# A change to a kernel

A Trainium2 kernel in Tile. Each change is traced through the code before it is run; then its result is given, and at the end why.

## The reference

~~~python
import numpy as np
import jax
import jax.numpy as jnp
def _softmax(x, axis=-1):
    return jax.nn.softmax(x, axis=axis)
def _gelu(x):
    return jax.nn.gelu(x, approximate=True)
def _silu(x):
    return jax.nn.silu(x)
def _sigmoid(x):
    return jax.nn.sigmoid(x)
def _layernorm(x, axis=-1, eps=1e-05):
    m = jnp.mean(x, axis=axis, keepdims=True)
    v = jnp.var(x, axis=axis, keepdims=True)
    return (x - m) / jnp.sqrt(v + eps)
def _scatter_add(tgt, idx, src, axis=0):
    return tgt.at[idx].add(src)
def _segment_sum(src, seg, n):
    return jax.ops.segment_sum(src, seg, n)
kernel_name = 'mk_seq_preln_d1_jaxref_r2_91e817'
def setup_inputs(seed: int=0):
    np.random.seed(seed)
    _w = jnp.asarray
    def _L0_attn_setup():
        import jax, jax.numpy as jnp
        import numpy as np
        import math
        PHI = (1 + math.sqrt(5)) / 2
        TABLE_SIZE = 2048
        TWO_PI = 2.0 * math.pi
        _ang = np.arange(TABLE_SIZE, dtype=np.float32) * (TWO_PI / TABLE_SIZE)
        SIN_T = jnp.asarray(np.sin(_ang))
        COS_T = jnp.asarray(np.cos(_ang))
        def lookup_sin_cos(theta):
            pos = theta / TWO_PI % 1.0 * TABLE_SIZE
            i0f = jnp.floor(pos)
            frac = pos - i0f
            i0 = i0f.astype(jnp.int32) % TABLE_SIZE
            i1 = (i0 + 1) % TABLE_SIZE
            s = SIN_T[i0] * (1.0 - frac) + SIN_T[i1] * frac
            c = COS_T[i0] * (1.0 - frac) + COS_T[i1] * frac
            return (s, c)
        key = jax.random.key(seed)
        ks = jax.random.split(key, 8)
        B, S, D, H = (2, 1024, 512, 16)
        dh = D // H
        return {'x': jax.random.normal(ks[0], (B, S, D), dtype=jnp.float32), 'w_q': jax.random.normal(ks[1], (H, dh), dtype=jnp.float32) * 0.02, 'b_q': jnp.zeros((H, dh), jnp.float32), 'phi_q': jnp.full((H, dh), PHI, jnp.float32), 'w_k': jax.random.normal(ks[2], (H, dh), dtype=jnp.float32) * 0.02, 'b_k': jnp.zeros((H, dh), jnp.float32), 'phi_k': jnp.full((H, dh), PHI, jnp.float32), 'w_v': jax.random.normal(ks[3], (H, dh), dtype=jnp.float32) * 0.02, 'b_v': jnp.zeros((H, dh), jnp.float32), 'w_out': jax.random.normal(ks[4], (D,), dtype=jnp.float32) * 0.02, 'b_out': jnp.zeros((D,), jnp.float32)}
    _L0_attn_in = _L0_attn_setup()
    def _L0_ffn_setup():
        import jax, jax.numpy as jnp
        import numpy as np
        E = 8
        K = 2
        CAPACITY_FACTOR = 1.25
        key = jax.random.key(seed)
        ks = jax.random.split(key, 4)
        B, T, C, H = (8, 1024, 512, 2048)
        x = jax.random.normal(ks[0], (B, T, C), jnp.float32)
        Wr = jax.random.normal(ks[1], (C, E), jnp.float32) * 0.02
        br = jnp.zeros((E,), jnp.float32)
        W1 = jax.random.normal(ks[2], (E, C, H), jnp.float32) * 0.02
        b1 = jnp.zeros((E, H), jnp.float32)
        W2 = jax.random.normal(ks[3], (E, H, C), jnp.float32) * 0.02
        b2 = jnp.zeros((E, C), jnp.float32)
        return {'x': x, 'Wr': Wr, 'br': br, 'W1': W1, 'b1': b1, 'W2': W2, 'b2': b2}
    _L0_ffn_in = _L0_ffn_setup()
    _d = {'L0_attn_x': _L0_attn_in['x'], 'L0_attn_w_q': _L0_attn_in['w_q'], 'L0_attn_b_q': _L0_attn_in['b_q'], 'L0_attn_phi_q': _L0_attn_in['phi_q'], 'L0_attn_w_k': _L0_attn_in['w_k'], 'L0_attn_b_k': _L0_attn_in['b_k'], 'L0_attn_phi_k': _L0_attn_in['phi_k'], 'L0_attn_w_v': _L0_attn_in['w_v'], 'L0_attn_b_v': _L0_attn_in['b_v'], 'L0_attn_w_out': _L0_attn_in['w_out'], 'L0_attn_b_out': _L0_attn_in['b_out'], 'L0_ffn_Wr': _L0_ffn_in['Wr'], 'L0_ffn_br': _L0_ffn_in['br'], 'L0_ffn_W1': _L0_ffn_in['W1'], 'L0_ffn_b1': _L0_ffn_in['b1'], 'L0_ffn_W2': _L0_ffn_in['W2'], 'L0_ffn_b2': _L0_ffn_in['b2']}
    _x0 = _d['L0_attn_x']
    _d['L0_attn_x'] = jax.random.normal(jax.random.fold_in(jax.random.key(seed), 1), (8, 1024, 512), dtype=_x0.dtype)
    del _x0
    return _d
def reference(L0_attn_x, L0_attn_w_q, L0_attn_b_q, L0_attn_phi_q, L0_attn_w_k, L0_attn_b_k, L0_attn_phi_k, L0_attn_w_v, L0_attn_b_v, L0_attn_w_out, L0_attn_b_out, L0_ffn_Wr, L0_ffn_br, L0_ffn_W1, L0_ffn_b1, L0_ffn_W2, L0_ffn_b2):
    def _L0_attn_ref(x, w_q, b_q, phi_q, w_k, b_k, phi_k, w_v, b_v, w_out, b_out):
        import jax, jax.numpy as jnp
        import numpy as np
        import math
        PHI = (1 + math.sqrt(5)) / 2
        TABLE_SIZE = 2048
        TWO_PI = 2.0 * math.pi
        _ang = np.arange(TABLE_SIZE, dtype=np.float32) * (TWO_PI / TABLE_SIZE)
        SIN_T = jnp.asarray(np.sin(_ang))
        COS_T = jnp.asarray(np.cos(_ang))
        def lookup_sin_cos(theta):
            pos = theta / TWO_PI % 1.0 * TABLE_SIZE
            i0f = jnp.floor(pos)
            frac = pos - i0f
            i0 = i0f.astype(jnp.int32) % TABLE_SIZE
            i1 = (i0 + 1) % TABLE_SIZE
            s = SIN_T[i0] * (1.0 - frac) + SIN_T[i1] * frac
            c = COS_T[i0] * (1.0 - frac) + COS_T[i1] * frac
            return (s, c)
        B, S, D = x.shape
        H, dh = w_q.shape
        scale = math.sqrt(2 * dh)
        t = jnp.arange(S, dtype=x.dtype).reshape(1, S, 1, 1)
        xh = x.reshape(B, S, H, dh)
        theta_q = xh / (1.0 + jnp.abs(w_q)) + b_q + t * phi_q
        sin_q, cos_q = lookup_sin_cos(theta_q)
        Q = jnp.concatenate([cos_q, sin_q], axis=-1)
        theta_k = xh / (1.0 + jnp.abs(w_k)) + b_k + t * phi_k
        sin_k, cos_k = lookup_sin_cos(theta_k)
        K = jnp.concatenate([cos_k, sin_k], axis=-1)
        theta_v = xh / (1.0 + jnp.abs(w_v)) + b_v
        sin_v, cos_v = lookup_sin_cos(theta_v)
        V = cos_v + sin_v
        scores = jnp.einsum('bqhd,bkhd->bhqk', Q, K) / scale
        causal = jnp.triu(jnp.ones((S, S), dtype=bool), k=1)
        scores = jnp.where(causal, -jnp.inf, scores)
        attn = jax.nn.softmax(scores, axis=-1)
        out = jnp.einsum('bhqk,bkhd->bqhd', attn, V).reshape(B, S, D)
        theta_out = out / (1.0 + jnp.abs(w_out)) + b_out
        sin_o, cos_o = lookup_sin_cos(theta_out)
        return cos_o + sin_o
    def _L0_ffn_ref(x, Wr, br, W1, b1, W2, b2):
        import jax, jax.numpy as jnp
        import numpy as np
        E = 8
        K = 2
        CAPACITY_FACTOR = 1.25
        B, T, C = x.shape
        cap = max(1, int(T / E * CAPACITY_FACTOR))
        probs = jax.nn.softmax(x @ Wr + br, axis=-1)
        topk_p, topk_e = jax.lax.top_k(probs, K)
        e_flat = topk_e.reshape(B, T * K)
        p_flat = topk_p.reshape(B, T * K)
        oh = jax.nn.one_hot(e_flat, E, dtype=jnp.int32)
        pos_all = jnp.cumsum(oh, axis=1) - oh
        pos = jnp.take_along_axis(pos_all, e_flat[:, :, None], axis=2)[:, :, 0]
        keep = pos < cap
        b_idx = jnp.arange(B)[:, None]
        flat_idx = (e_flat * B + b_idx) * cap + jnp.minimum(pos, cap - 1)
        x_rep = jnp.broadcast_to(x[:, :, None, :], (B, T, K, C)).reshape(B, T * K, C)
        buf = jnp.zeros((E * B * cap, C), x.dtype).at[flat_idx.reshape(-1)].add((x_rep * keep[:, :, None].astype(x.dtype)).reshape(-1, C))
        buf = buf.reshape(E, B * cap, C)
        h = jax.nn.relu(jnp.einsum('enc,ech->enh', buf, W1) + b1[:, None, :])
        y = jnp.einsum('enh,ehc->enc', h, W2) + b2[:, None, :]
        y_tok = y.reshape(E * B * cap, C)[flat_idx.reshape(-1)].reshape(B, T * K, C)
        y_tok = y_tok * (p_flat * keep.astype(x.dtype))[:, :, None]
        return y_tok.reshape(B, T, K, C).sum(axis=2)
    x = L0_attn_x
    x = x + _L0_attn_ref(_layernorm(x, axis=-1), L0_attn_w_q, L0_attn_b_q, L0_attn_phi_q, L0_attn_w_k, L0_attn_b_k, L0_attn_phi_k, L0_attn_w_v, L0_attn_b_v, L0_attn_w_out, L0_attn_b_out)
    x = x + _L0_ffn_ref(_layernorm(x, axis=-1), L0_ffn_Wr, L0_ffn_br, L0_ffn_W1, L0_ffn_b1, L0_ffn_W2, L0_ffn_b2)
    return x
~~~

## The kernel

This version passes the check below. Parts that the changes do not touch are left out, as marked.

~~~python
import math
from contextlib import ExitStack
import numpy as np
import concourse.bass as bass
import concourse.tile as tile
from concourse import mybir
from concourse.masks import make_identity
from concourse._compat import with_exitstack
F32 = mybir.dt.float32
I32 = mybir.dt.int32
BF16 = mybir.dt.bfloat16
AF = mybir.ActivationFunctionType
ALU = mybir.AluOpType
AX = mybir.AxisListType
PSUM = bass.MemoryType.PSUM
DRAM = bass.MemoryType.DRAM
P = 128
B, S, D = 8, 1024, 512
H, DH = 16, 32
NT = B * S
NTT = S // P
NCH = D // P
HPC = P // DH
E, HID, TOPK = 8, 2048, 2
CAP = int(S / E * 1.25)
SLOTS = B * CAP
JR = SLOTS // P
NSLOT = E * SLOTS
NHC = HID // P
EPS = 1e-5
TABLE = 2048
STEP = 2.0 * math.pi / TABLE
PER_RAD = TABLE / (2.0 * math.pi)
FINE = 2.0**16
FRACTION = 0xFFFF
TURN_SHIFT = 5
STEP_ACT = float(np.nextafter(np.float32(math.pi / 2.0**31), np.float32(0)))
COS_HALF = math.cos(STEP / 2)
LIFT = 2.0 / (2.0 * math.tan(STEP / 2)) ** 2
UNIT = COS_HALF / LIFT
SUM_SHIFT = TABLE / 8
# ... lines 42 to 47 stand in the diff
    ctx: ExitStack,
    tc: tile.TileContext,
    x,
    w_q,
    b_q,
    phi_q,
    w_k,
    b_k,
    phi_k,
    w_v,
    b_v,
    w_out,
    b_out,
    Wr,
    br,
    W1,
    b1,
    W2,
    b2,
    out,
):
    nc = tc.nc
    const = ctx.enter_context(tc.tile_pool(name="const", bufs=1))
    dram = ctx.enter_context(tc.tile_pool(name="dram", bufs=1, space=DRAM))
# ... lines 72 to 77 stand in the diff
    nc.vector.memset(quarter_c, math.pi / 2)
    split_c = const.tile([P, 1], F32, name="split_c")
# ... lines 80 to 87 stand in the diff
    nc.gpsimd.affine_select(
        out=before,
        in_=ones,
        compare_op=ALU.is_gt,
        fill=0.0,
        base=0,
        pattern=[[1, P]],
        channel_multiplier=-1,
    )
    future = const.tile([P, P], BF16, name="future")
    nc.vector.memset(future, 0.0)
    nc.gpsimd.affine_select(
        out=future,
        in_=future,
        compare_op=ALU.is_ge,
        fill=FUTURE,
        base=0,
# ... lines 105 to 115 stand in the diff
        allow_small_or_imprecise_dtypes=True,
    )
    e_row_low = const.tile([P, E], F32, name="e_row_low")
    nc.vector.tensor_scalar(e_row_low, e_row, float(E), None, ALU.subtract)
    dropped = const.tile([P, NTT, TOPK], F32, name="dropped")
    nc.gpsimd.iota(
# ... lines 122 to 129 stand in the diff
    vecs = const.tile([P, 6 * NCH], F32, name="vecs")
    inv_qk = const.tile([P, 2 * NCH], F32, name="inv_qk")
    def magnitude(t):
        nc.vector.scalar_tensor_tensor(t, t, -1.0, t, ALU.mult, ALU.max)
        nc.vector.tensor_scalar(t, t, 1.0, None, ALU.add)
        nc.vector.reciprocal(t, t)
    def wrap(t, spare):
        nc.vector.tensor_scalar(spare, t, ROUNDT, ROUNDT, ALU.add, ALU.subtract)
        nc.vector.tensor_tensor(t, t, spare, ALU.subtract)
    inv_v = const.tile([P, D], F32, name="inv_v")
    nc.sync.dma_start(inv_v, w_v.rearrange("h d -> (h d)").partition_broadcast(P))
    bias_v = const.tile([P, D], F32, name="bias_v")
    nc.sync.dma_start(bias_v, b_v.rearrange("h d -> (h d)").partition_broadcast(P))
    bias_o = const.tile([P, D], F32, name="bias_o")
    nc.sync.dma_start(bias_o, b_out.partition_broadcast(P))
    inv_o = const.tile([P, H // 2], F32, name="inv_o")
# ... lines 146 to 152 left out
    with tc.tile_pool(name="setup", bufs=1) as setup, tc.tile_pool(
        name="setup_ps", bufs=1, space=PSUM
    ) as setup_ps:
        vec_in = setup.tile([6 * NCH, P], F32, name="vec_in")
        for i, v in enumerate((w_q, w_k, b_q, b_k, phi_q, phi_k)):
            nc.sync.dma_start(
                vec_in[i * NCH : (i + 1) * NCH, :], v.rearrange("(c h) d -> c (h d)", h=HPC)
            )
        b1_in = setup.tile([E * NHC, P], F32, name="b1_in")
        nc.sync.dma_start(b1_in, b1.rearrange("e (c p) -> (e c) p", p=P))
        ps = setup_ps.tile([P, 6 * NCH], F32, name="ps_vec")
        nc.tensor.transpose(ps, vec_in, ident[: 6 * NCH, : 6 * NCH])
        nc.vector.tensor_copy(vecs, ps)
        ps = setup_ps.tile([P, P], F32, name="ps_b1")
        nc.tensor.transpose(ps, b1_in, ident)
        nc.vector.tensor_copy(b1_t, ps)
        wqk = vecs[:, : 2 * NCH]
        nc.vector.tensor_copy(inv_qk, wqk)
        magnitude(inv_qk)
        nc.vector.tensor_scalar(inv_qk, inv_qk, UNITS, None, ALU.mult)
        spare = setup.tile([P, D], F32, name="spare")
        magnitude(inv_v)
        nc.vector.tensor_scalar(inv_v, inv_v, UNITS, None, ALU.mult)
        for t in (bias_v, bias_o):
            nc.vector.tensor_scalar(t, t, UNITS, SUM_SHIFT * FINE, ALU.mult, ALU.add)
            wrap(t, spare)
        zero = setup.tile([P, D], F32, name="zero")
# ... lines 180 to 182 left out
        empty = setup.tile([P, E, JR, 2], I32, name="empty")
        nc.vector.memset(empty, 0)
        nc.gpsimd.iota(
            empty[:, :, :, 0], pattern=[[0, E], [0, JR]], base=NT, channel_multiplier=1
        )
        nc.sync.dma_start(
            slot_d[:NSLOT, :].rearrange("(e p j) c -> p e (j c)", e=E, p=P),
            empty.rearrange("p e j c -> p e (j c)"),
        )
    with ExitStack() as actx:
        actx.enter_context(
# ... lines 194 to 200 stand in the diff
        qkp = pool("qkp", 3)
        vp = pool("vp", 1)
        ep = pool("ep", 1)
        avp = pool("avp", 2)
        small = pool("small", 2)
        row2 = pool("row2", 2)
        ps_sc = pool("ps_sc", 2, space=PSUM)
        ps_av = pool("ps_av", 2, space=PSUM)
        ps_tr = pool("ps_tr", 2, space=PSUM)
        v_tiles = []
        for i in range(2):
            vt = vp.tile([P, NTT, HPC, 2 * DH], F32, name=f"v_{i}", tag=f"v_{i}")
            nc.vector.memset(vt[:, :, :, DH:], 0.0)
# ... lines 214 to 233 stand in the diff
                nc.sync.dma_start(
                    xt[:, 4 * h : 4 * h + 4, :], token_tiles(x[b])[:, 4 * h : 4 * h + 4, :]
                )
            st = small.tile([P, NTT, NCH, nc.vector.BN_STATS_DIM], F32, name="st_mid")
            mid_tiles[b] = (xt, st)
        def layernorm1(b, h):
            xt = xn_tiles[b][h]
            mv = small.tile([P, 4, nc.vector.BN_AGGR_DIM], F32, name="mv1")
            for t in range(4):
                st = small.tile([P, nc.vector.BN_STATS_DIM], F32, name="st")
# ... lines 244 to 249 stand in the diff
                    ALU.subtract, ALU.mult,
                )
        def split(p, r):
            nc.vector.tensor_scalar(r, p, TURN_SHIFT, None, ALU.logical_shift_left)
            nc.vector.tensor_scalar(p, p, FRACTION, None, ALU.bitwise_and)
        def square(f):
            nc.scalar.activation(f.bitcast(F32), f, AF.Square, bias=split_c, scale=1.0 / FINE)
        def sine(r):
            nc.scalar.activation(r.bitcast(F32), r, AF.Sin, scale=STEP_ACT)
        def times(out, f, s):
            nc.vector.scalar_tensor_tensor(out, f.bitcast(F32), LIFT, s, ALU.add, ALU.mult)
        bases = {}
        def load_base(n):
            b, c = divmod(n, NCH)
# ... lines 264 to 273 stand in the diff
            else:
                nc.sync.dma_start(p, base_d[c])
            bases[n] = p
        def qk_pre(n):
            b, c = divmod(n, NCH)
            base = bases.pop(n)
            p = qkt.tile([P, 2, S], I32, name="qk_f")
            r = qkt.tile([P, 2, S], I32, name="qk_r")
            for h in range(2):
                ps = ps_tr.tile([P, 4, P], F32, name="ps_t")
                for t in range(4):
                    nc.tensor.transpose(
                        ps[:, t, :], xn_tiles[b][h][:, t, c * P : (c + 1) * P], ident
                    )
                for i in range(2):
                    cols = (slice(None), i, slice(512 * h, 512 * (h + 1)))
                    nc.vector.scalar_tensor_tensor(
                        p[cols], ps.rearrange("p t q -> p (t q)"),
                        inv_qk[:, i * NCH + c : i * NCH + c + 1], base[cols], ALU.mult, ALU.add,
                    )
            split(p, r)
# ... lines 295 to 304 stand in the diff
            sine(r)
        def qk_post(st):
            c, f, s = st[0], st[1], st[2].bitcast(F32)
            times(c, f, c)
            times(s, f, s)
            pairs = []
            for pr in range(2):
                t = qkp.tile([P, 2, S], F32, name="qk")
                for a in range(2):
                    src = slice((2 * pr + a) * DH, (2 * pr + a + 1) * DH)
                    nc.sync.dma_start(t[a * 64 : a * 64 + DH, :, :], c[src, :, :])
                    nc.sync.dma_start(t[a * 64 + DH : a * 64 + 2 * DH, :, :], s[src, :, :])
                pairs.append(t)
            return pairs
        def by_token(t):
            return t.rearrange("p (t f) -> p t f", f=P)
        def along(row, c, n=NTT):
            return row[:, c * P : (c + 1) * P].unsqueeze(1).to_broadcast([P, n, P])
        def v_pre(n):
            b, c = divmod(n, NCH)
            t = trig.tile([P, S], F32, name="v_p", bufs=1)
            p = t.bitcast(I32)
            r = trig.tile([P, S], I32, name="t_r")
            for h in range(2):
                nc.vector.tensor_tensor(
                    by_token(t)[:, 4 * h : 4 * h + 4, :],
                    xn_tiles[b][h][:, :, c * P : (c + 1) * P], along(inv_v, c, 4), ALU.mult,
                )
            nc.vector.tensor_tensor(by_token(p), by_token(t), along(bias_v, c), ALU.add)
            split(p, r)
            return p, r
# ... lines 336 to 339 left out
        def o_pre(n, pos):
            c = n % NCH
            p = pos.bitcast(I32)
            r = trig.tile([P, S], I32, name="t_r")
            nc.vector.tensor_tensor(by_token(p), by_token(pos), along(bias_o, c), ALU.add)
            split(p, r)
            return p, r
        def o_post(n, st):
            f, s = st[0], st[1].bitcast(F32)
            b, ch = divmod(n, NCH)
            times(s, f, s)
            xt, stats = mid_tiles[b]
            xs = xt[:, :, ch * P : (ch + 1) * P]
            nc.vector.scalar_tensor_tensor(xs, by_token(s), SUM_UNIT, xs, ALU.mult, ALU.add)
            for t in range(NTT):
                nc.vector.bn_stats(stats[:, t, ch, :], xt[:, t, ch * P : (ch + 1) * P])
# ... lines 356 to 359 left out
        def scores(pair, h):
            es = []
            for kb, (q0, w) in enumerate(blocks(h)):
                ps = ps_sc.tile([P, 2, 512], F32, name="ps_s")
                own = kb >= 4 * h
                for a in range(2):
                    r = slice(a * 64, (a + 1) * 64)
                    nc.tensor.matmul(
                        ps[:, a, :w], lhsT=pair[r, 1, kb * P : (kb + 1) * P],
                        rhs=pair[r, 0, q0 : q0 + w], start=True, stop=not own,
                    )
                if own:
                    for a in range(2):
                        nc.tensor.matmul(
                            ps[:, a, :P], lhsT=ident_b, rhs=future, start=False, stop=True
                        )
                e = ep.tile([P, 2, w], F32, name=f"e_{w}", bufs=6 if w == 512 else 2)
                nc.scalar.activation(
                    e, ps[:, :, :w], AF.Exp, scale=UNIT * UNIT / math.sqrt(2 * DH)
                )
                es.append(e)
                yield es
        def attend(n, pr, h, es):
            vt = v_tiles[n % 2]
            av = ps_av.tile([P, 512], F32, name="av")
            for kb, (q0, w) in enumerate(blocks(h)):
                if kb:
                    yield
                for a in range(2):
                    nc.tensor.matmul(
                        av[a * 64 : (a + 1) * 64, q0 - 512 * h :], lhsT=vt[:, kb, 2 * pr + a, :],
                        rhs=es[kb][:, a, :], start=(kb == 0), stop=(kb == 4 * h + 3),
                    )
            av_sb = avp.tile([P, 512], F32, name="av_sb")
# ... lines 394 to 400 stand in the diff
                    try:
                        got = next(gens[i])
# ... lines 403 to 410 stand in the diff
                nc.tensor.transpose(ps[:, t, :], av_sb[:, t * P : (t + 1) * P], ident)
            av = ps.rearrange("p t (a f) -> p t a f", a=2)
            rec = small.tile([P, 4, 2, 1], F32, name="rec")
            nc.vector.reciprocal(rec, av[:, :, :, DH : DH + 1])
            dst = p.rearrange("p (t a d) -> p t a d", a=HPC, d=DH)
            nc.vector.tensor_tensor(
                dst[:, 4 * h : 4 * h + 4, 2 * pr : 2 * pr + 2, :], av[:, :, :, :DH],
                rec.to_broadcast([P, 4, 2, DH]), ALU.mult,
            )
        scatters = []
        def scatter_some(k):
            for _ in range(min(k, len(scatters))):
                idx, src = scatters.pop(0)
                nc.gpsimd.indirect_dma_start(
                    out=slot_d, out_offset=bass.IndirectOffsetOnAxis(ap=idx, axis=0),
                    in_=src, in_offset=None,
                )
        def router(b):
            xt, stats = mid_tiles[b]
            nc.sync.dma_start(token_tiles(out[b * S : (b + 1) * S, :]), xt)
            mv = small.tile([P, NTT, nc.vector.BN_AGGR_DIM], F32, name="mv")
            for t in range(NTT):
                nc.vector.bn_aggr(mv[:, t, :], stats[:, t, :, :].rearrange("p c s -> p (c s)"))
            rstd = inverse_root(mv[:, :, 1], "rstd")
# ... lines 435 to 466 stand in the diff
            def t2(name):
                return small.tile([P, NTT], F32, name=name)
            def each(t):
                return t.unsqueeze(2).to_broadcast([P, NTT, E])
            def every(t):
                return t.unsqueeze(1).to_broadcast([P, NTT, E])
# ... lines 473 to 478 stand in the diff
            TT(prob, prob, each(top), ALU.mult)
            gate = small.tile([P, NTT, TOPK], F32, name="gate")
            exp_id = small.tile([P, NTT, TOPK], F32, name="exp_id")
            hot = []
            for k in range(TOPK):
                nc.vector.tensor_reduce(gate[:, :, k], prob, AX.X, ALU.max)
                TT(tmp, prob, each(gate[:, :, k]), ALU.is_equal)
                STT(tmp, tmp, -float(E), every(e_row), ALU.mult, ALU.add)
                nc.vector.tensor_reduce(exp_id[:, :, k], tmp, AX.X, ALU.min)
                oh = t3(f"hot_{k}")
                TT(oh, every(e_row_low), each(exp_id[:, :, k]), ALU.is_equal)
                if k + 1 < TOPK:
                    STT(prob, oh, -2.0, prob, ALU.mult, ALU.add)
                hot.append(oh)
            mask, prior = t3("mask"), t3("prior")
            TT(mask, hot[0], hot[1], ALU.add)
# ... lines 495 to 502 stand in the diff
            nc.tensor.matmul(flat(place), lhsT=ones, rhs=flat(prior), start=False, stop=True)
            spot = small.tile([P, NTT, TOPK], F32, name="spot")
            for k in range(TOPK):
                TT(tmp, hot[k], place, ALU.mult)
                nc.vector.tensor_reduce(spot[:, :, k], tmp, AX.X, ALU.add)
            keep = small.tile([P, NTT, TOPK], F32, name="keep")
            nc.vector.tensor_scalar(keep, spot, float(CAP), None, ALU.is_lt)
            STT(spot, exp_id, float(SLOTS), spot, ALU.mult, ALU.add)
            STT(spot, spot, float(E * SLOTS + b * CAP), dropped, ALU.add, ALU.subtract)
            TT(spot, spot, keep, ALU.mult)
            TT(spot, spot, dropped, ALU.add)
            slot = small.tile([P, NTT, TOPK], I32, name="slot")
            nc.vector.tensor_copy(slot, spot)
            meta = small.tile([P, NTT, TOPK, 2], I32, name="meta")
            nc.gpsimd.iota(
                meta[:, :, :, 0], pattern=[[P, NTT], [0, TOPK]], base=b * S, channel_multiplier=1
            )
            nc.vector.tensor_copy(meta[:, :, :, 1].bitcast(F32), gate)
            for t in range(NTT):
                for k in range(TOPK):
# ... lines 523 to 611 stand in the diff
        hp = pool("hp", 24)
        xep = pool("xep", 2)
        gp = pool("gp", 4)
        yp = pool("yp", 3)
        bp = pool("bp", 2)
        mp = pool("mp", 1)
        ps_h = pool("ps_h", 3, space=PSUM)
        ps_y = pool("ps_y", 3, space=PSUM)
        ps_x = pool("ps_x", 2, space=PSUM)
        meta = mp.tile([P, E, JR, 2], I32, name="slots")
        nc.sync.dma_start(
            meta.rearrange("p e j c -> p e (j c)"),
            slot_d[:NSLOT, :].rearrange("(e p j) c -> p e (j c)", e=E, p=P),
        )
        NQ = 4
        HQ = HID // NQ
        weights = {}
        def load_weights(e):
            w1s, w2s = [], []
            b2_b = bp.tile([P, D], F32, name="b2_b")
            nc.sync.dma_start(b2_b, b2[e].partition_broadcast(P))
            for q in range(NQ):
                t = wp.tile([P, NCH, HQ], F32, name="w1")
# ... lines 635 to 637 left out
                w1s.append(t)
            for q in range(NQ):
                t = wp.tile([P, HQ // P, D], F32, name="w2")
# ... lines 641 to 643 left out
                w2s.append(t)
            weights[e] = (w1s, w2s, b2_b)
        chunks = []
        for e in range(E):
            for j0 in range(0, JR, 4):
                chunks.append((e, j0, min(4, JR - j0)))
        def gather(e, j0, nj):
            rows_ = []
            for j in range(j0, j0 + nj):
                xg = gp.tile([P, D], F32, name="xg")
# ... lines 654 to 657 left out
                rows_.append(xg)
            return rows_
        def turn(rows_):
            xe = xep.tile([P, NCH, 4 * P], F32, name="xe")
            for jl, xg in enumerate(rows_):
                ps = ps_x.tile([P, NCH, P], F32, name="ps_g")
                for c in range(NCH):
                    nc.tensor.transpose(ps[:, c, :], xg[:, c * P : (c + 1) * P], ident)
                nc.vector.tensor_copy(xe[:, :, jl * P : (jl + 1) * P], ps)
# ... lines 667 to 669 left out
        for i, (e, j0, nj) in enumerate(chunks):
# ... lines 671 to 675 left out
            if j0 == 0 and e + 1 < E:
                load_weights(e + 1)
            hs = []
            for hc in range(NHC):
                ps = ps_h.tile([P, 4 * P], F32, name="ps_hid")
                for c in range(NCH):
                    nc.tensor.matmul(
                        ps[:, :nn],
                        lhsT=w1s[hc // NQ][:, c, (hc % NQ) * P : (hc % NQ + 1) * P],
                        rhs=xe[:, c, :nn], start=(c == 0), stop=(c == NCH - 1),
                    )
                ht = hp.tile([P, 4 * P], F32, name="hid")
                nc.scalar.activation(
                    ht[:, :nn], ps[:, :nn], AF.Relu, bias=b1_t[:, e * NHC + hc : e * NHC + hc + 1]
                )
                hs.append(ht)
            for jl in range(nj):
                ps = ps_y.tile([P, D], F32, name="ps_out")
                for hc in range(NHC):
                    nc.tensor.matmul(
                        ps, lhsT=hs[hc][:, jl * P : (jl + 1) * P], rhs=w2s[hc // NQ][:, hc % NQ, :],
                        start=(hc == 0), stop=(hc == NHC - 1),
                    )
                yt = yp.tile([P, D], F32, name="y")
                nc.vector.tensor_tensor(yt, ps, b2_b, ALU.add)
                nc.vector.tensor_scalar(
                    yt, yt, meta[:, e, j0 + jl, 1:2].bitcast(F32), None, ALU.mult
                )
                nc.gpsimd.indirect_dma_start(
                    out=out,
                    out_offset=bass.IndirectOffsetOnAxis(ap=meta[:, e, j0 + jl, 0:1], axis=0),
                    in_=yt, in_offset=None, compute_op=ALU.add,
# ... lines 708 to 713 left out
def kernel(**inputs):
# ... lines 715 to 717 left out
    from concourse import mybir as _mybir
    from concourse.bass_utils import run_bass_kernel_spmd as _run
    nc = _bacc.Bacc("TRN2", target_bir_lowering=False, num_devices=1)
    arrays, args = {}, []
    for name in _INS:
        a = _np.ascontiguousarray(inputs[name])
        arrays[f"in_{name}_dram"] = a
        args.append(
            nc.dram_tensor(
                f"in_{name}_dram", a.shape, _mybir.dt.from_np(a.dtype), kind="ExternalInput"
            ).ap()
        )
    args.append(nc.dram_tensor("out_0_dram", (NT + P, D), F32, kind="ExternalOutput").ap())
# ... lines 731 to 733 left out
    return r.results[0]["out_0_dram"][:NT].reshape(B, S, D)
~~~

## The check

Each version is built for the chip and then run in the instruction-level simulator with its race detector on. The run must end, and the outputs must be finite and agree with the reference within bounds. A version can fail by a data race, a semaphore race, a deadlock, NaN or inf, wrong values, a read of memory that it has not written, or a refusal by the build. The simulator fills memory that was never written with NaN and refuses most reads of bytes that still belong to an earlier tile. Tile gives a tile its slot at its first write; tiles of one tag take their slots in the order in which the code first writes them, while other ready work may be reordered; a deadlock over slots is found when the kernel is built. The race detector takes semaphore waits and drains, with what follows from them, as order. Queue order serves between TensorE's matmuls and transposes, except in the row-tile case below; on another engine it does not order a compute instruction's write after an earlier compute instruction's read, whatever the distance. It also counts as data races, when nothing orders them, two engines on one PSUM bank and 32-partition quadrant, reads included; two matmuls from different row tiles of one tiling mode into one bank and quadrant; and two Pool instructions in which different Q7 cores both read or both write the same 16 partitions, the cores being counted from each operand's start partition. A wait on an engine's compute instruction covers its earlier compute instructions. Most reads of SBUF or PSUM bytes last written under another tensor's name are refused, padding included.

## Change 1, to the kernel above

~~~diff
--- before.py
+++ after.py
@@ -42,6 +42,7 @@
 SUM_UNIT = math.sqrt(2.0) * UNIT
 UNITS = PER_RAD * FINE
 ROUNDT = 1.5 * 2.0**23 * TABLE * FINE
+ROOT_GUESS = float(0x5F3759DF)
 FUTURE = -1.0e15
 @with_exitstack
 def preln_attn_moe_kernel(
@@ -72,6 +73,19 @@
     xn2_d = dram.tile([NT + P, D], F32, name="xn2_d")
     slot_d = dram.tile([NSLOT + S * TOPK, 2], I32, name="slot_d")
     base_d = dram.tile([NCH, P, 2, S], F32, name="base_d")
+    xctx = ExitStack()
+    xnp = xctx.enter_context(tc.tile_pool(name="xnp", bufs=4))
+    xn_tiles = {}
+    def token_tiles(dram_rows):
+        return dram_rows.rearrange("(t p) d -> p t d", p=P)
+    def load_x(b):
+        halves = []
+        for h in range(2):
+            xt = xnp.tile([P, 4, D], F32, name="xn")
+            nc.sync.dma_start(xt, token_tiles(x[b])[:, 4 * h : 4 * h + 4, :])
+            halves.append(xt)
+        xn_tiles[b] = halves
+    load_x(0)
     ident = const.tile([P, P], F32, name="ident")
     make_identity(nc, ident)
     quarter_c = const.tile([P, 1], F32, name="quarter_c")
@@ -80,8 +94,6 @@
     nc.vector.memset(split_c, -0.5)
     ident_b = const.tile([P, P], BF16, name="ident_b")
     nc.vector.tensor_copy(ident_b, ident)
-    neg_half = const.tile([P, NTT], F32, name="neg_half")
-    nc.vector.memset(neg_half, -0.5)
     ones = const.tile([P, P], F32, name="ones")
     nc.vector.memset(ones, 1.0)
     before = const.tile([P, P], F32, name="before")
@@ -105,11 +117,6 @@
         pattern=[[1, P]],
         channel_multiplier=-1,
     )
-    time_row = const.tile([P, S], F32, name="time_row")
-    nc.gpsimd.iota(
-        time_row, pattern=[[1, S]], base=0, channel_multiplier=0,
-        allow_small_or_imprecise_dtypes=True,
-    )
     e_row = const.tile([P, E], F32, name="e_row")
     nc.gpsimd.iota(
         e_row, pattern=[[1, E]], base=0, channel_multiplier=0,
@@ -122,8 +129,13 @@
         dropped, pattern=[[P * TOPK, NTT], [1, TOPK]], base=NSLOT, channel_multiplier=TOPK,
         allow_small_or_imprecise_dtypes=True,
     )
-    wr_sb = const.tile([P, NCH, E], F32, name="wr_sb")
-    nc.sync.dma_start(wr_sb, Wr.rearrange("(c p) e -> p c e", p=P))
+    wr_sb = const.tile([P, NCH, 32], F32, name="wr_sb")
+    nc.vector.memset(wr_sb, 0.0)
+    nc.sync.dma_start(wr_sb[:, :, :E], Wr.rearrange("(c p) e -> p c e", p=P))
+    gather_e = const.tile([P, E], F32, name="gather_e")
+    nc.vector.tensor_reduce(
+        gather_e, ident.rearrange("p (c k) -> p k c", k=32)[:, :E, :], AX.X, ALU.add
+    )
     br_b = const.tile([P, E], F32, name="br_b")
     nc.sync.dma_start(br_b, br.partition_broadcast(P))
     b1_t = const.tile([P, E * NHC], F32, name="b1_t")
@@ -194,7 +206,6 @@
             tc.manual_schedule(engines={mybir.EngineType.Activation, mybir.EngineType.PE})
         )
         pool = lambda name, bufs, **kw: actx.enter_context(tc.tile_pool(name=name, bufs=bufs, **kw))
-        xnp = pool("xnp", 4)
         xmp = pool("xmp", 1)
         qkt = pool("qkt", 1)
         trig = pool("trig", 2)
@@ -214,20 +225,21 @@
             nc.vector.memset(vt[:, :, :, DH : DH + 1], 1.0 / (SUM_UNIT * UNITS))
             v_tiles.append(vt)
         def inverse_root(var, name):
-            rstd = small.tile([P, var.shape[1]], F32, name=name)
-            nc.vector.tensor_scalar(rstd, var, EPS, None, ALU.add)
-            nc.gpsimd.tensor_tensor(rstd, rstd, neg_half[:, : var.shape[1]], ALU.pow)
-            return rstd
-        xn_tiles, mid_tiles = {}, {}
-        def token_tiles(dram_rows):
-            return dram_rows.rearrange("(t p) d -> p t d", p=P)
-        def load_x(b):
-            halves = []
-            for h in range(2):
-                xt = xnp.tile([P, 4, D], F32, name="xn")
-                nc.sync.dma_start(xt, token_tiles(x[b])[:, 4 * h : 4 * h + 4, :])
-                halves.append(xt)
-            xn_tiles[b] = halves
+            n = var.shape[1]
+            v = small.tile([P, n], F32, name=f"{name}_v")
+            y = small.tile([P, n], F32, name=name)
+            t = small.tile([P, n], F32, name=f"{name}_t")
+            nc.vector.tensor_scalar(v, var, EPS, None, ALU.add)
+            nc.vector.tensor_scalar(
+                y.bitcast(I32), v.bitcast(I32), -0.5, ROOT_GUESS, ALU.mult, ALU.add
+            )
+            nc.vector.tensor_scalar(v, v, -0.5, None, ALU.mult)
+            for _ in range(4):
+                nc.vector.tensor_tensor(t, y, y, ALU.mult)
+                nc.vector.tensor_tensor(t, t, v, ALU.mult)
+                nc.vector.scalar_tensor_tensor(y, t, 1.5, y, ALU.add, ALU.mult)
+            return y
+        mid_tiles = {}
         def load_mid(b):
             xt = xmp.tile([P, NTT, D], F32, name="x_mid")
             for h in range(2):
@@ -244,6 +256,17 @@
                 nc.vector.bn_stats(st, xt[:, t, :])
                 nc.vector.bn_aggr(mv[:, t, :], st)
             rstd = inverse_root(mv[:, :, 1], "rstd1")
+            if b == 0:
+                off = small.tile([P, 4], F32, name="off1", bufs=1)
+                nc.vector.scalar_tensor_tensor(
+                    off, mv[:, :, 0], -1.0, rstd, ALU.mult, ALU.mult
+                )
+                for t in range(4):
+                    nc.scalar.activation(
+                        xt[:, t, :], xt[:, t, :], AF.Identity, bias=off[:, t : t + 1],
+                        scale=rstd[:, t : t + 1],
+                    )
+                return
             for t in range(4):
                 nc.vector.tensor_scalar(
                     xt[:, t, :], xt[:, t, :], mv[:, t, 0:1], rstd[:, t : t + 1],
@@ -264,10 +287,14 @@
             p = qkt.tile([P, 2, S], F32, name="qk_base")
             if b == 0:
                 r = qkt.tile([P, 2, S], F32, name="qk_c")
+                nc.gpsimd.iota(
+                    p, pattern=[[0, 2], [1, S]], base=0, channel_multiplier=0,
+                    allow_small_or_imprecise_dtypes=True,
+                )
                 for i in range(2):
                     phi = vecs[:, (4 + i) * NCH + c : (4 + i) * NCH + c + 1]
                     bias = vecs[:, (2 + i) * NCH + c : (2 + i) * NCH + c + 1]
-                    nc.vector.tensor_scalar(p[:, i, :], time_row, phi, bias, ALU.mult, ALU.add)
+                    nc.vector.tensor_scalar(p[:, i, :], p[:, i, :], phi, bias, ALU.mult, ALU.add)
                 nc.vector.tensor_scalar(p, p, UNITS, None, ALU.mult)
                 wrap(p, r)
                 nc.sync.dma_start(base_d[c], p)
@@ -295,10 +322,13 @@
             return p, r
         def qk_abs(st):
             f, r = st
-            square(f)
             c = qkt.tile([P, 2, S], F32, name="qk_c")
-            nc.scalar.activation(c, r, AF.Abs)
-            return c, f, r
+            for i in range(2):
+                nc.scalar.activation(c[:, i, :], r[:, i, :], AF.Abs)
+                yield c, f, r
+            for i in range(2):
+                square(f[:, i, :])
+                yield c, f, r
         def qk_sin(st):
             c, f, r = st
             nc.scalar.activation(c, c, AF.Sin, bias=quarter_c, scale=-STEP_ACT)
@@ -394,7 +424,7 @@
             q = 2 * (n % NCH) + pr
             nc.vector.tensor_scalar(av_sb, av, inv_o[:, q : q + 1], None, ALU.mult)
             yield av_sb
-        def run(*gens, aside=iter(())):
+        def run(*gens, aside=()):
             last, live = [None] * len(gens), list(range(len(gens)))
             while live:
                 for i in list(live):
@@ -403,8 +433,14 @@
                         last[i] = got if got is not None else last[i]
                     except StopIteration:
                         live.remove(i)
-                next(aside, None)
+                for g in aside:
+                    next(g, None)
             return last
+        def rest(gen):
+            got = None
+            for got in gen:
+                pass
+            return got
         def turn(pr, h, av_sb, p):
             ps = ps_tr.tile([P, 4, P], F32, name="ps_t")
             for t in range(4):
@@ -435,32 +471,60 @@
             prob = small.tile([P, NTT, E], F32, name="prob")
             TT = nc.vector.tensor_tensor
             STT = nc.vector.scalar_tensor_tensor
-            def logits(t, xT):
-                lg = ps_tr.tile([P, E], F32, name="ps_t")
-                for c in range(NCH):
-                    nc.tensor.matmul(
-                        lg, lhsT=xT[:, c, :], rhs=wr_sb[:, c, :],
-                        start=(c == 0), stop=(c == NCH - 1),
-                    )
-                TT(prob[:, t, :], lg, br_b, ALU.add)
-            before_ = None
-            for t in range(NTT):
+            def rows(t):
                 xn = row2.tile([P, D], F32, name="xn2")
                 nc.vector.tensor_scalar(
                     xn, xt[:, t, :], mv[:, t, 0:1], rstd[:, t : t + 1], ALU.subtract, ALU.mult
                 )
                 r0 = b * S + t * P
                 nc.sync.dma_start(xn2_d[r0 : r0 + P, :], xn)
+                return xn
+            def features(xn, xT, i):
                 ps = ps_tr.tile([P, NCH, P], F32, name="ps_t")
                 for c in range(NCH):
                     nc.tensor.transpose(ps[:, c, :], xn[:, c * P : (c + 1) * P], ident)
-                xT = row2.tile([P, NCH, P], F32, name="xT")
-                nc.scalar.copy(xT, ps)
-                if before_ is not None:
-                    logits(*before_)
-                before_ = (t, xT)
+                nc.vector.tensor_copy(xT[:, :, i * P : (i + 1) * P], ps)
+            def parts(xT):
+                ps = ps_tr.tile([P, 2 * P], F32, name="ps_t")
+                for c in range(NCH):
+                    nc.tensor.matmul(
+                        ps[32 * c : 32 * (c + 1), :], lhsT=wr_sb[:, c, :], rhs=xT[:, c, :],
+                        start=True, stop=True, tile_position=(0, 32 * c),
+                    )
+                lg = row2.tile([P, 2 * P], F32, name="lg", bufs=1)
+                nc.vector.tensor_copy(lg, ps)
+                return lg
+            def whole(g, lg):
+                ps = ps_tr.tile([P, 2, E], F32, name="ps_t")
+                for i in range(2):
+                    nc.tensor.matmul(
+                        ps[:, i, :], lhsT=lg[:, i * P : (i + 1) * P], rhs=gather_e,
+                        start=True, stop=True,
+                    )
+                TT(
+                    prob[:, 2 * g : 2 * g + 2, :], ps,
+                    br_b.unsqueeze(1).to_broadcast([P, 2, E]), ALU.add,
+                )
+            ahead = rows(0)
+            yield
+            lg, xT_ = None, None
+            for g in range(NTT // 2):
+                if g:
+                    lg = parts(xT_)
+                xT_ = row2.tile([P, NCH, 2 * P], F32, name="xT", bufs=1)
+                for i in range(2):
+                    xn = ahead
+                    if 2 * g + i + 1 < NTT:
+                        ahead = rows(2 * g + i + 1)
+                    features(xn, xT_, i)
+                    if i == 0:
+                        yield
+                if g:
+                    whole(g - 1, lg)
                 yield
-            logits(*before_)
+            lg = parts(xT_)
+            yield
+            whole(NTT // 2 - 1, lg)
             yield
             def t3(name):
                 return small.tile([P, NTT, E], F32, name=name)
@@ -473,6 +537,7 @@
             top, tmp = t2("top"), t3("tmp")
             nc.vector.tensor_reduce(top, prob, AX.X, ALU.max)
             TT(prob, prob, each(top), ALU.subtract)
+            yield
             nc.scalar.activation(prob, prob, AF.Exp)
             nc.vector.tensor_reduce(top, prob, AX.X, ALU.add)
             nc.vector.reciprocal(top, top)
@@ -495,8 +560,7 @@
             nc.vector.memset(prior[:, 0, :], 0.0)
             for t in range(1, NTT):
                 TT(prior[:, t, :], prior[:, t - 1, :], mask[:, t - 1, :], ALU.add)
-            for _ in range(6):
-                yield
+            yield
             place = ps_tr.tile([P, NTT, E], F32, name="ps_t")
             flat = lambda t: t.rearrange("p t e -> p (t e)")
             nc.tensor.matmul(flat(place), lhsT=before, rhs=flat(mask), start=True, stop=False)
@@ -523,89 +587,104 @@
                     scatters.append((slot[:, t, k : k + 1], meta[:, t, k, :]))
             yield
         NCK = B * NCH
-        load_x(0)
+        load_base(0)
         for h in range(2):
             layernorm1(0, h)
-        load_base(0)
-        load_mid(0)
-        qk_st, v_st = qk_pre(0), v_pre(0)
-        qk_st = qk_abs(qk_st)
+        qk_st = rest(qk_abs(qk_pre(0)))
         qk_sin(qk_st)
+        pairs = qk_post(qk_st)
+        v_st = v_pre(0)
         sine(v_st[1])
         square(v_st[0])
-        pairs = qk_post(qk_st)
         v_post(0, v_st)
         load_base(1)
-        qk_st, v_st = qk_pre(1), v_pre(1)
-        load_base(2)
+        load_mid(0)
         last = None
         route = iter(())
+        def keep(box, gen):
+            for box[0] in gen:
+                yield
+        def after(wait, gen):
+            yield from wait
+            while next(gen, True) is None:
+                yield
         for n in range(NCK + 1):
             live, more, late = n < NCK, n + 1 < NCK, last is not None
             b, c = divmod(n, NCH)
-            scatter_some(4)
             if live:
                 pos_n = trig.tile([P, S], F32, name="o_p")
                 (e00,) = run(scores(pairs[0], 0))
+            if n == 0:
+                qk_st, v_st = qk_pre(1), v_pre(1)
+                load_base(2)
             if late:
                 e11, av10, pos = last
                 turn(1, 0, av10, pos)
+            if more:
+                places = [None]
+                asides = [keep(places, qk_abs(qk_st)), route]
+            else:
+                asides = [route]
             if live:
                 av11, e01 = run(
                     attend(n - 1, 1, 1, e11) if late else iter(()), scores(pairs[0], 1),
-                    aside=route,
-                )
-                for _ in route:
-                    pass
-                if c == 1 and b > 0:
-                    load_mid(b)
+                    aside=asides,
+                )
             else:
                 (av11,) = run(attend(n - 1, 1, 1, e11))
             if more:
-                qk_st = qk_abs(qk_st)
+                rest(asides[0])
+                qk_st = places[0]
                 square(v_st[0])
+            if c == 1 and b > 0:
+                load_mid(b)
             if live:
                 (av00,) = run(attend(n, 0, 0, e00))
             if late:
                 turn(1, 1, av11, pos)
                 o_st = o_pre(n - 1, pos)
-            scatter_some(4)
             if more:
                 qk_sin(qk_st)
                 sine(v_st[1])
             if late:
-                square(o_st[0])
                 sine(o_st[1])
             if more:
                 next_pairs = qk_post(qk_st)
                 v_post(n + 1, v_st)
-            if late:
-                o_post(n - 1, o_st)
             if live:
                 (av01,) = run(attend(n, 0, 1, e01))
                 turn(0, 0, av00, pos_n)
+                (e10,) = run(scores(pairs[1], 0))
+            if late:
+                square(o_st[0])
+                o_post(n - 1, o_st)
             if late and c == 0:
                 route = router(b - 1)
             if not live:
-                run(route)
+                rest(route)
                 break
-            scatter_some(4)
-            (e10,) = run(scores(pairs[1], 0))
             if n + 2 < NCK:
                 qk_st = qk_pre(n + 2)
                 v_st = v_pre(n + 2)
             if n + 3 < NCK:
                 load_base(n + 3)
             turn(0, 1, av01, pos_n)
-            e11, av10 = run(scores(pairs[1], 1), attend(n, 1, 0, e10), aside=route)
-            if c in (0, 1) and b + 1 < B:
-                if c == 0:
-                    load_x(b + 1)
-                layernorm1(b + 1, c)
-            scatter_some(4)
+            wait = iter(range(5)) if late and c == 0 else iter(())
+            e11, av10 = run(
+                scores(pairs[1], 1), attend(n, 1, 0, e10), aside=[after(wait, route)]
+            )
+            if c == 1:
+                rest(route)
+            scatter_some(len(scatters))
+            if c == 0 and b + 1 < B:
+                load_x(b + 1)
+            if c == 1 and b + 1 < B:
+                for h in range(2):
+                    layernorm1(b + 1, h)
             last = (e11, av10, pos_n)
             pairs = next_pairs if more else None
         scatter_some(len(scatters))
+    xctx.close()
     with ExitStack() as fctx:
         pool = lambda name, bufs, **kw: fctx.enter_context(tc.tile_pool(name=name, bufs=bufs, **kw))
         wp = pool("wp", 6)
~~~

### Trace

1. The hunks, in diff order.
 - `ROOT_GUESS` constant.
 - `xnp`, `load_x`, `token_tiles` hoisted; `load_x(0)` is issued before setup.
 - `neg_half` and `time_row` removed.
 - `wr_sb` widened to [P,4,32] and zeroed; new `gather_e` [P,8].
 - `inverse_root` moves from a Pool `pow` to a VectorE bit guess plus four steps, adding small tags `_v`, `_t`.
 - `layernorm1` for b == 0 runs on ScalarE, with tag `off1`.
 - `load_base` fills `p` by iota.
 - `qk_abs` becomes a generator.
 - `run` takes several asides; `rest` is new.
 - Router: logits in pairs of token tiles through `parts`/`whole`, tags `xT`, `lg` with bufs=1, PSUM tag `ps_t`.
 - Main loop reordered: `load_mid`, `o_post`, `square`, scatters, `layernorm1`. `xctx.close()` follows `actx`.

2. Hoisted pool. `xnp` opens before setup and closes after `actx` and before `fctx`, so the nesting stays last-in first-out. It holds 4 × 8 KiB either way. Later growth: `lg` 1 KiB, `wr_sb` 384 B, `gather_e` 32 B and a few 32-byte small tags; against that, `time_row` frees 4 KiB. `xT` is 1 × 4 KiB where it was 2 × 2 KiB. The sum shrinks.

3. Removed names. `neg_half` was read in the old `inverse_root`, `time_row` in the old `load_base`; both reads are replaced. No other printed line uses them.

4. `inverse_root`. The bits of v, about 1.06e9, are read as int32, converted, multiplied by -0.5 and added to 1597463007. The Trainium skill states that VectorE computes in fp32 and converts integers. Rounding there costs on the order of 128 units of 2^23, which only disturbs a guess already a few percent off. Then `v` becomes -0.5v, and y(1.5 - 0.5·v·y²) runs four times: 3.4e-2, 2e-3, 5e-6, then fp32 rounding. The value is right. `v`, `y`, `t` are all written before being read.

5. ScalarE layernorm. `off` is -mean·rstd and the activation gives x·rstd + off. Scale and bias are [128,1] pointers, which ACTIVATE takes. `off1` has one slot; the h=1 write follows the four h=0 reads, none of which needs anything later.

6. `load_base`. The iota covers [P,2,S] with pattern `[[0, 2], [1, S]]`, so both halves get 0..1023, then `p[:, i, :]` is scaled in place. `qk_base` has one slot: base 1 is read by `qk_pre(1)` before `load_base(2)`, and `qk_pre(n + 2)` precedes `load_base(n + 3)`. Its scratch `qk_c` also has one slot. In trip 0, `load_base(2)` comes before the aside that allocates c, and `load_base(3)` after `qk_post`. No overlap is left.

7. `qk_abs`. Each Abs reads `r[:, i, :]` and writes half of c; the two squares follow. `keep` stores the tuple in `places[0]`. Four yields fit in the nine rounds of step 9, and `rest(asides[0])` drains it before `qk_st = places[0]`. Sine in place on r comes only in `qk_sin`, after both Abs. Before the loop, `rest(qk_abs(...))` returns the last tuple.

8. Router algebra. `wr_sb[:, c, :]` is [128,32] and xT[:, c, :] is [128,256], so output is [32,256] at partitions 32c: 1 KiB in one bank. Could four matmuls into one bank conflict? They share rows 0–127 and differ by column tile; the Trainium skill says column tiles may use one bank on disjoint partitions, and `has_written` clears per quadrant. `tile_position=(0, 32 * c)` matches the output start. `gather_e[p,e]` sums ident[p, 32c+e], which is 1 where p mod 32 = e, so `whole` sums the four partials per expert. Columns 8–31 of `wr_sb` are zeroed, so all of `lg` is finite. Two `start=True` groups in `whole` share a bank: the second clears bits, not data, and nothing accumulates afterwards.

9. Is `x_mid` (one slot) reloaded while the router still has reads to issue? `scores` for h=1 yields 8 times, so `run` makes 9 rounds. In trip 4b, `wait` uses 5, leaving 4 advances of the route: rows(0); features 0; features 1; `parts` and features 2. In trip 4b+1 the first `run` with `route` among its asides has 9 rounds, so advances 5–13. `rows(7)` is issued in advance 8 (g=3, i=0). `load_mid(b)` follows the run, after every read of the old `xt`. `o_post(4b)` comes later still, with the new tile. The `after` wrapper uses `next(gen, True)`, so dropping it does not close the route.

10. Router slots. `xn2` has two: `rows(t+1)` is written before `features(t)`, and `rows(t+2)` after it. `parts(xT_)` reads xT before its successor is written; `whole(g - 1, lg)` reads lg before the next `parts`. Each `ps_t` is emptied by a VectorE instruction that needs no later PE work, so the fixed PE order makes no cycle over two slots. `place` starts and ends within one advance.

11. Moved `o_post`. `sine(o_st[1])` still precedes `qk_post`, and `square(o_st[0])` now follows the `e10` scores. `t_r` (two slots) holds v_pre(n+1) and o_pre(n-1); `v_pre(n + 2)` comes after both are consumed. `o_p` holds pos and pos_n; the next is written next trip. `turn(0, 0, av00, pos_n)` uses the other slot. `times` in `o_post` still follows both activations.

12. x tiles. `load_x(b+1)` is at c=0, normalised at c=1, first used by `qk_pre(4b+4)` at trip 4b+2. Tiles of b-1 were last used at trip 4b-3. The four slots suffice.

13. Last trips. n=31 has `asides = [route]` only; n=32 does `o_post(31)`, creates router(7) and drains it by `rest(route)`, then the scatters flush. Scatters elsewhere flush after `rest(route)` at c=1, with `slot` and `meta` still held.

14. Weighing. No fault was found. The riskiest new access is the column-tiled `parts` output, closed by disjoint quadrants at `ps[32 * c : 32 * (c + 1), :]`; next is the `x_mid` reload, closed by the advance count. What remains is the builder's acceptance of the float arithmetic on int32 views and `tile_position`, and a near-tie in routing. The forecast is a pass.

Verdict before the run: it passes the check (chance of passing: 82 in 100).

### Result

The version passed the check. It also gave the right result on a Trainium2 chip.

## Why change 1 passed

A near version gave wrong values:

~~~text
output 0 (8, 1024, 512): relative error 3.586e-02 (under 2e-2 is asked for); farthest at (2, 558, 278): 1.1543442010879517 for 1.645661473274231
~~~

From that version to this one:

~~~diff
--- before.py
+++ after.py
@@ -607,5 +607,6 @@
         def after(wait, gen):
             yield from wait
-            yield from gen
+            while next(gen, True) is None:
+                yield
         for n in range(NCK + 1):
             live, more, late = n < NCK, n + 1 < NCK, last is not None
~~~

The fragile place is the host-side generator chain, which decides what instructions get emitted. `aside=[after(wait, route)]` is a temporary: when `run` returns, the `after` generator is dropped and closed while suspended. In the near version it hung in `yield from gen`, and closing a delegating generator closes its inner one. That is a Python rule, visible in the code.

At trip 4b (b ≥ 1) `run` makes 9 rounds; `wait` takes 5, so `route` advances 4 times and is then dead. `rest(route)` at c == 1 finds nothing left. The `whole` sums, the top-k and the `scatters.append` calls of that batch are never reached, its slots keep the empty token indices that setup wrote (`base=NT` plus the partition), and its rows in `out` keep `x_mid` without the expert term. This holds for batches 0 to 6; batch 7 is drained directly by `rest(route)`.

The message fits: finite values, relative error 3.586e-02, farthest point in batch 2. That the missing term alone gives this figure is likely.

Here `while next(gen, True) is None: yield` advances `route` without delegating, so the close stops at `after`, and the name `route` keeps the generator alive for later trips. The router yields only None, so True marks its end.

The trace in hindsight. Step 9 decided it: "The `after` wrapper uses `next(gen, True)`, so dropping it does not close the route" is exactly the protection that the near version lacks. Its counts hold: 9 rounds, 5 waits, 4 advances, then advances 5 to 13, with `rows(7)` in advance 8. 

Step 9's eight yields rest on `blocks(h)`, which is left out, though `stop=(kb == 4 * h + 3)` implies eight for h = 1. The pass settles the doubts of step 14: the build accepts `tile_position` and the float arithmetic on int32 views, and routing agrees within bounds. The separate chip result shows the same there.

To carry over. When emission is driven by Python generators, check what happens to an inner generator when a temporary wrapper around it is dropped half-way: `yield from` passes the close on, whereas stepping with `next` leaves the inner one alive.
